# A change to a kernel

A Trainium2 kernel in raw Bass. Each change is traced through the code before it is run; then its result is given, and at the end why.

## The kernel

This version passes the check below. Parts that the changes do not touch are left out, as marked.

~~~python
from contextlib import ExitStack
import concourse.bass as bass
from concourse import mybir
F32 = mybir.dt.float32
F32R = mybir.dt.float32r
I32 = mybir.dt.int32
ALU = mybir.AluOpType
ACT = mybir.ActivationFunctionType
AX = mybir.AxisListType.X
P = 128
NEG = -1e30
SLOPE = 0.2
EPS = 1e-5
def at_least(eng, sem, value):
    if not isinstance(value, int) or value > 0:
        eng.wait_ge(sem, value)
def pause(eng, sem, value, own):
    if not isinstance(value, int) or value > 0:
        eng.wait_ge(sem, value)
        eng.sem_inc(own, 1)
class Steps:
    def __init__(self, eng, sem, per):
        self.eng, self.sem, self.per, self.base, self.k = eng, sem, per, 0, 0
# ... lines 24 to 29 stand in the diff
    def wait(self):
        self.eng.wait_ge(self.sem, self.base + self.k)
def graph_net(nc, x, adj, w_proj, w_att, b_att, attn_w, attn_b, w1, b1, w2, b2, g1, beta1, g2, beta2, out):
    B, N, D = x.shape
    H, K2 = w_att.shape
    HK = K2 // 2
    L, _, F = w1.shape
    NT = B * N // P
    GPT = P // N
    KD = D // P
    CF = F // P
    TG = 4
    NG = NT // TG
    TOK = TG * P
    QG = 4
    LAPS = NG // QG
    SLOTS = L * QG
    WC = D + 2 * H
    HC = HK + 1
    RING = 2
# ... lines 50 to 54 left out
    def row(ap, n):
        return ap.rearrange("(a n) -> a n", a=1).broadcast_to([P, n])
    ctx = ExitStack()
    with ctx:
        def sb(name, shape, dt=F32, where=None):
            return (where or ctx).enter_context(nc.sbuf_tensor(name, shape, dt))
        def sem(name):
            return ctx.enter_context(nc.semaphore(name))
        bank = [ctx.enter_context(nc.psum_tensor(f"bank{i}", [P, 512], F32)) for i in range(8)]
        ident = sb("ident", [P, P])
        node_of = sb("node_of", [P, N])
        same_graph = sb("same_graph", [P, P])
        minus_half = sb("minus_half", [P, TG])
        w1_hi, w1_lo = (sb(n, [P, L, KD, F], F32R) for n in ("w1_hi", "w1_lo"))
        w2_hi, w2_lo = (sb(n, [P, L, CF, D], F32R) for n in ("w2_hi", "w2_lo"))
        b1_col = sb("b1_col", [P, L, CF])
        g1_row = sb("g1_row", [P, L, D])
# ... lines 72 to 74 left out
        with first:
# ... lines 76 to 124 left out
            HEAD, LAG = 16, 10
# ... lines 126 to 148 left out
            def _(sp):
# ... lines 150 to 159 left out
                with nc.allow_non_contiguous_dma(reason="small columns, broadcast rows"):
                    for k in range(KD):
                        sp.dma_start(wcat[:, k, 0:D], w_proj[k * P:(k + 1) * P, :]).then_inc(s_cat, 16)
                    for i in range(2):
                        sp.dma_start(watt_row[:, i], w_att[:, i * HK:(i + 1) * HK].rearrange("(a h) k -> a h k", a=1)
                                     .broadcast_to([P, H, HK])).then_inc(s_cat, 16)
# ... lines 166 to 186 left out
            def _(pe):
                def step(tau, t):
                    if isinstance(tau, int) and tau < 2 * L:
# ... lines 190 to 193 left out
                        for c in range(half * CF // 2, (half + 1) * CF // 2):
                            for k in range(KD):
                                mm = pe.matmul(bank[7][:, H * HC + l * CF + c:H * HC + l * CF + c + 1],
                                               raw[:, l, k * F + c * P:k * F + (c + 1) * P], beta1_col[:, l, k:k + 1],
                                               start=(k == 0), stop=(k == KD - 1))
                        mm.then_inc(s_bias, 1)
# ... lines 200 to 208 left out
                    if has(T):
# ... lines 210 to 213 left out
                        for k in range(KD):
                            mm = pe.transpose(bank[r % 2][:, k * P:(k + 1) * P], hrelu[:, r % 2, k * P:(k + 1) * P], ident[:])
                        mm.then_inc(q_tr, 1)
                    T, r = tau - 8, (t - 8)
                    if has(T):
# ... lines 219 to 223 left out
                        for h in range(H):
                            mm = pe.matmul(bank[7][:, h * HC:(h + 1) * HC], weights_T[:, r % 2, h, :],
                                           xh[:, r % 4, h, :], start=True, stop=True)
                        mm.then_inc(q_ag, 1)
                    T, r = tau - 7, (t - 7)
                    if has(T):
                        pe.wait_ge(q_e, 2 * T + 2)
                        at_least(pe, q_ev, 2 * T)
                        for h in range(H):
                            mm = pe.transpose(bank[5 + h // 4][:, (h % 4) * P:(h % 4 + 1) * P], weights[:, h, :], ident[:])
                        mm.then_inc(q_wt, 1)
                    T, r = tau - 3, (t - 3)
                    if has(T):
# ... lines 237 to 242 left out
                        for k in range(KD):
                            for p, (a, w) in enumerate(((hT_hi, wcat_hi), (hT_hi, wcat_lo), (hT_lo, wcat_hi))):
                                mm = pe.matmul(bank[2 + r % 2][:, 0:WC], a[:, r % 2, k * P:(k + 1) * P], w[:, k, :],
# ... lines 246 to 249 left out
            def _(act):
# ... lines 251 to 256 left out
                def step(tau, t):
# ... lines 258 to 274 left out
                    if has(T):
                        act.wait_ge(q_nmr, T + 1)
                        at_least(act, q_tr, T - 1)
                        act.activation(hrelu[:, r % 2, :], xin[:, T % XR, :], ACT.Relu,
                                       bias=nmr[:, r % 4, 0:1], scale=rstd[:, r % 4, 0:1]).then_inc(q_h, 1)
# ... lines 280 to 287 left out
                    if has(T):
                        act.wait_ge(q_wt, T + 1)
                        at_least(act, q_ag, T - 1)
                        for b in range(2):
                            act.copy(weights_T[:, r % 2, 4 * b:4 * b + 4, :].rearrange("p h i -> p (h i)"),
                                     bank[5 + b][:]).then_inc(q_ev, 1)
                    T, r = tau - 10, (t - 10)
                    if has(T):
# ... lines 296 to 298 left out
                        act.activation(x_act[:, T % 8, :],
                                       x_res[:, T % 8, :], ACT.Relu,
                                       bias=nmr[:, (r + 1) % 4, 1:2], scale=rstd[:, (r + 1) % 4, 1:2]).then_inc(q_act, 1)
# ... lines 302 to 310 left out
                    if isinstance(tau, int) and tau == HEAD - 1:
                        act.wait_ge(s_w2, 16 * L)
                        act.sem_inc(s_ready, 1)
                steps(act, step)
            @blk.gpsimd
            def _(pool):
                pool.memset(ident[:], 0.0).then_inc(s_fill, 1)
                pool.memset(node_of[:], 0.0).then_inc(s_fill, 1)
                pool.memset(minus_half[:], -0.5).then_inc(s_const, 1)
# ... lines 320 to 328 left out
                def step(tau, t):
                    S, r = tau - 1, (t - 1)
                    if counted(S):
                        pool.wait_ge(q_mv, S + 1)
                        at_least(pool, q_act, S - 12)
                        pool.tensor_tensor(rstd[:, r % 4, :], vare[:, r % 4, :], minus_half[:, 0:2], ALU.pow).then_inc(q_rs, 1)
                    T, r = tau - 6, (t - 6)
                    if has(T):
                        pool.wait_ge(q_msk, T + 1)
                        at_least(pool, q_d, T)
                        pool.tensor_tensor(scored[:], masked[:], a_src[:, r % 4, :].unsqueeze(2).broadcast_to([P, H, N]),
                                           ALU.add).then_inc(q_sc, 1)
# ... lines 341 to 350 left out
                    if has(T):
                        pool.wait_ge(q_asd, 2 * T + 2)
                        at_least(pool, q_bc, T - 1)
                        pool.tensor_tensor(dst_diag[:, r % 2], node_of[:].unsqueeze(1).broadcast_to([P, H, N]),
                                           a_dst[:, r % 4, :].unsqueeze(2).broadcast_to([P, H, N]), ALU.mult).then_inc(q_diag, 1)
                    T, r = tau - 8, (t - 8)
                    if has(T):
# ... lines 358 to 360 left out
                        pool.tensor_tensor(x_res[:, T % 8, :], headout[:], xin[:, T % XR, :], ALU.add).then_inc(q_res, 1)
# ... lines 362 to 365 left out
            def _(dve):
# ... lines 367 to 370 left out
                dve.wait_ge(s_cat, 16 * (KD + 2))
                done = 0
                for k in range(KD):
                    for i in range(2):
                        if done:
                            dve.wait_ge(s_su, done)
                        dve.tensor_tensor(prod[:], wcat[:, k, 0:D].rearrange("p (h k) -> p h k", h=H), watt_row[:, i],
                                          ALU.mult).then_inc(s_su, 1)
                        dve.wait_ge(s_su, done + 1)
                        dve.tensor_reduce(wcat[:, k, D + i * H:D + (i + 1) * H], prod[:], AX, ALU.add).then_inc(s_su, 1)
# ... lines 381 to 387 left out
                score = Steps(dve, q_vs, 4)
                heads = Steps(dve, q_vh, 2)
                def step(tau, t):
                    scores = tau - 6
                    if has(scores):
                        dve.wait_ge(q_ne, scores + 1)
                        dve.wait_ge(q_bc, scores + 1)
                        at_least(dve, q_sc, scores)
                        dve.tensor_tensor(masked[:], bank[4][:].rearrange("p (h j) -> p h j", h=H),
                                          no_edge[:].unsqueeze(1).broadcast_to([P, H, N]), ALU.add).then_inc(q_msk, 1)
                    S, s = tau - 1, (t - 1)
                    if counted(S):
                        dve.wait_ge(q_mean, S + 1)
                        dve.tensor_scalar(vare[:, s % 4].unsqueeze(2), mv[:, s % 4, :, 1:2], EPS, None, ALU.add).then_inc(q_mv, 1)
                    if has(tau):
                        if t % 4 == 0:
                            pause(dve, q_ld, 32 * (tau // 4 + 1), q_own)
                        dve.bn_stats(stats[:, 0, :], xin[:, tau % XR, :]).then_inc(q_s0, 1)
                    if has(scores):
                        score.unit(scores)
                        dve.wait_ge(q_msk, scores + 1)
# ... lines 409 to 415 left out
                    if isinstance(tau, int) and tau == 2 * L:
                        dve.wait_ge(s_bias, 2 * L)
                        dve.tensor_tensor(b1_col[:].rearrange("p l c -> p (l c)"), bank[7][:, H * HC:H * HC + L * CF],
                                          b1_raw[:].rearrange("p l c -> p (l c)"), ALU.add).then_inc(s_b1, 1)
# ... lines 420 to 425 left out
                    if has(scores):
                        score.wait()
                        score.done(dve.tensor_tensor(top_s[:], top[:], a_src[:, (t - 6) % 4, :], ALU.add))
                    if counted(S):
                        dve.wait_ge(q_rs, S + 1)
                        dve.scalar_tensor_tensor(nmr[:, s % 4].unsqueeze(2), mv[:, s % 4, :, 0:1], -1.0,
                                                 rstd[:, s % 4].unsqueeze(2), ALU.mult, ALU.mult).then_inc(q_nmr, 1)
                    if has(tau - 9):
                        pause(dve, q_res, tau - 8, q_own)
                        dve.bn_stats(stats[:, 1, :], x_res[:, (tau - 9) % 8, :]).then_inc(q_s1, 1)
                    if has(T):
                        heads.wait()
# ... lines 438 to 441 left out
                    if has(tau):
                        pause(dve, q_s0, tau + 1, q_own)
                        last = dve.bn_aggr(mv[:, t % 4, 0, :], stats[:, 0, :])
                    if has(tau - 9):
                        pause(dve, q_s1, tau - 8, q_own)
                        last = dve.bn_aggr(mv[:, t % 4, 1, :], stats[:, 1, :])
                    if counted(tau):
                        last.then_inc(q_mean, 1)
                    T = tau - 5
                    if has(T):
                        dve.tensor_scalar(no_edge[:], adjin[:, T % XR, :], 0.0, NEG, ALU.is_le, ALU.mult).then_inc(q_ne, 1)
                    if has(scores):
                        score.wait()
                        score.done(dve.scalar_tensor_tensor(top_l[:], top_s[:], SLOPE, top_s[:], ALU.mult, ALU.max))
                        dve.wait_ge(q_sc, scores + 1)
                        score.done(dve.scalar_tensor_tensor(leaky[:], scored[:], SLOPE, scored[:], ALU.mult, ALU.max))
                    T, r = tau - 4, (t - 4)
                    if has(T):
# ... lines 460 to 465 left out
                        dve.tensor_tensor(a_src[:, r % 4, :], X[:, D:D + H], batt_row[:], ALU.add).then_inc(q_asd, 1)
                        dve.tensor_copy(a_dst[:, r % 4, :], X[:, D + H:D + 2 * H]).then_inc(q_asd, 1)
                    if has(scores):
                        score.wait()
                        at_least(dve, q_e, 2 * scores)
                        dve.tensor_tensor(shifted[:], leaky[:], top_l[:].unsqueeze(2).broadcast_to([P, H, N]),
                                          ALU.subtract).then_inc(q_d, 1)
                    if splits_w1(tau):
                        part = tau - FIRST_PART
                        l, q = part // 4, part % 4
                        high, low = (w[:, l].rearrange("p c f -> p (c f)")[:, q * W1P:(q + 1) * W1P] for w in (w1_hi, w1_lo))
                        dve.wait_ge(s_whi, part + 1)
                        dve.scalar_tensor_tensor(low, raw[:, l, q * W1P:(q + 1) * W1P], g1_col[:, l, q // 2:q // 2 + 1],
                                                 high.bitcast(F32), ALU.mult, ALU.subtract).then_inc(s_wlo, 1)
                steps(dve, step)
        second = ExitStack()
        with second:
            c1_row, g2_row, beta2_row = (sb(n, [P, L, D], where=second) for n in ("c1_row", "g2_row", "beta2_row"))
            x_cur = sb("x_cur", [P, QG, TG, D], where=second)
            x_fin = sb("x_fin", [P, 2, TG, D], where=second)
            adj_raw = sb("adj_raw", [P, QG, TG, N], I32, where=second)
            mask = sb("mask", [P, QG, TG, N], where=second)
            mask_sum = sb("mask_sum", [P, TG, N], where=second)
            dots = sb("dots", [P, D], where=second)
            s_src, s_dst = (sb(n, [P, TG], where=second) for n in ("s_src", "s_dst"))
            src_b = sb("src_b", [P, TG], where=second)
            diag2 = sb("diag2", [P, TG, N], where=second)
            masked2, scored2, leaky2, shifted2 = (sb(n, [P, TG, N], where=second)
                                                  for n in ("masked2", "scored2", "leaky2", "shifted2"))
            top2, top2_s, top2_l = (sb(n, [P, TG], where=second) for n in ("top2", "top2_s", "top2_l"))
# ... lines 496 to 521 stand in the diff
            s_atT, s_atk, s_agg = sem("attn_T_ready"), sem("attn_T_kept"), sem("aggregated")
            s_inv, s_u, s_sta, s_mva = sem("row_sums"), sem("residual_a"), sem("a_stats"), sem("a_mean_var")
            s_rsa, s_nma, s_n = sem("a_rstd"), sem("a_shift"), sem("n_ready")
            s_nT, s_nhi, s_nlo, s_base = sem("nT"), sem("nT_hi_ready"), sem("nT_lo_ready"), sem("base_ready")
            s_b, s_g2, s_c1 = sem("bias_rows_loaded"), sem("g2_rows_loaded"), sem("c1_row_made")
            b2_row = y_tok[:, 0, 0:L, :]
            blk = second.enter_context(nc.Block())
            def slots(eng, before, some, after):
                before()
                some(0, range(1), False)
                with eng.Fori(0, LAPS - 1) as i:
                    some(i, range(1, SLOTS + 1), False)
                some(LAPS - 1, range(1, SLOTS), True)
# ... lines 535 to 540 stand in the diff
                    n = lap * QG + g
                    sp.dma_start(x_cur[:, g], act_d[:, bass.ts(n, TG), :]).then_inc(s_in[g], 16)
                    sp.dma_start(adj_raw[:, g], adj_v[:, bass.ts(n, TG), :]).then_inc(s_in[g], 16)
                def load_res(lap, g):
                    n = lap * QG + g
                    sp.dma_start(x_fin[:, g % 2], res_d[:, bass.ts(n, TG), :]).then_inc(s_res[g % 2], 16)
                def before():
                    load(0, 0)
                    with nc.allow_non_contiguous_dma(reason="broadcast rows"):
                        for dst, src, done in ((c1_row[:], beta1, s_b), (b2_row, b2, s_b),
                                               (g2_row[:], g2, s_g2), (beta2_row[:], beta2, s_g2)):
                            sp.dma_start(dst.rearrange("p l d -> p (l d)"),
                                         row(src.rearrange("l d -> (l d)"), L * D)).then_inc(done, 16)
# ... lines 554 to 557 left out
                def refill(i, g, last):
                    if not last:
                        pause(sp, s_u, TG * (i * SLOTS + (L - 1) * QG + g + 1), s_own_sp)
                        load(i + 1, g)
                def put_out(i, g, last):
# ... lines 563 to 568 left out
                    elif not last:
                        load_res(i + 1, g - 2)
                def lap(i, last):
                    for g in range(3):
                        refill(i, g, last)
                    put_out(i, 0, last)
                    refill(i, 3, last)
                    for g in range(1, QG):
                        put_out(i, g, last)
                before()
                with sp.Fori(0, LAPS - 1) as i:
                    lap(i, False)
# ... lines 581 to 589 stand in the diff
                    pe.wait_ge(s_at, GPT * (V + 1))
                    for t in range(TG):
                        mm = pe.transpose(ATT_T[:, t * P:(t + 1) * P], attn[:, t, :], ident[:])
                    mm.then_inc(s_atT, 1)
                def aggregate(V, s):
                    l, g = layer_group(s)
                    pe.wait_ge(s_atk, V + 1)
                    for t in range(TG):
                        mm = pe.matmul(AGG[t // 2][:, (t % 2) * D:(t % 2 + 1) * D], attn_T[:, t, :], x_cur[:, g, t, :],
                                       start=True, stop=True)
                    mm.then_inc(s_agg, 1)
                def turn_n(V, s):
                    for k in range(KD):
# ... lines 603 to 628 stand in the diff
                def before():
                    spread(0, 0)
                    turn_attn(0, 0)
                    aggregate(0, 0)
                    spread(1, 1)
                    turn_n(0, 0)
# ... lines 635 to 665 stand in the diff
                        act.activation(y_tok[:, par, t, :], y_tok[:, par, t, :], ACT.Identity, bias=nm_f[:, t:t + 1],
                                       scale=rs_f[:, t:t + 1]).then_inc(s_yn, 1)
                def exp(V, s):
                    act.wait_ge(s_sh, V + 1)
                    at_least(act, s_atT, V)
                    for g in range(GPT):
                        act.activation(attn[g * N:(g + 1) * N, :, g * N:(g + 1) * N],
                                       shifted2[g * N:(g + 1) * N], ACT.Exp).then_inc(s_at, 1)
                def keep_attn(V, s):
                    act.wait_ge(s_atT, V + 1)
                    at_least(act, s_agg, V)
                    act.copy(attn_T[:].rearrange("p t i -> p (t i)"), ATT_T[:]).then_inc(s_atk, 1)
# ... lines 678 to 684 stand in the diff
                        act.wait_ge(s_nT, KD * V + k + 1)
                        act.copy(nT_hi[:, s % 2, k, :], NT_B[k][:]).then_inc(s_nhi, 1)
                def before():
                    act.wait_ge(s_zero, 1)
                    exp(0, 0)
                    keep_attn(0, 0)
                    norm_n(0, 0)
                    split_n(0, 0)
                    exp(1, 1)
# ... lines 694 to 709 stand in the diff
                def after(U):
                    norm_y(U, (SLOTS - 1) % 2, range(TG))
                slots(act, before, some, after)
            @blk.gpsimd
# ... lines 714 to 731 stand in the diff
                        pool.wait_ge(s_x, 2 * U + 6)
                        pool.wait_ge(s_res[g % 2], 16 * (i * (QG // 2) + g // 2 + 1))
                        pool.tensor_tensor(x_fin[:, g % 2], x_fin[:, g % 2], y, ALU.add).then_inc(s_fin, 1)
# ... lines 735 to 782 stand in the diff
                        dve.wait_ge(s_fin, i * QG + s + 1 - (L - 1) * QG)
# ... lines 784 to 804 stand in the diff
                    if ts[0] == 0:
                        if l == 0:
                            dve.wait_ge(s_in[g], 32 * (i + s // SLOTS + 1))
                        else:
                            dve.wait_ge(s_x, 2 * (V - QG) + 6)
                    for t in ts:
                        for j, dst in enumerate((s_src, s_dst)):
                            n = 2 * t + j
                            at_least(dve, s_dots, 8 * V + n)
                            dve.tensor_tensor_reduce(dots[:], x_cur[:, g, t, :], att_row[:, l, j, :], 1.0, 0.0,
                                                     ALU.mult, ALU.add, dst[:, t:t + 1]).then_inc(s_dots, 1)
                def diagonal(i, s):
                    l, g = layer_group(s)
                    V = i * SLOTS + s
                    dve.wait_ge(s_dots, 2 * TG * (V + 1))
                    at_least(dve, s_spread, V)
                    dve.tensor_tensor(diag2[:], node_of[:].unsqueeze(1).broadcast_to([P, TG, N]),
                                      s_dst[:].unsqueeze(2).broadcast_to([P, TG, N]), ALU.mult).then_inc(s_dg, 1)
                    score.unit(V)
                    score.done(dve.tensor_scalar(src_b[:], s_src[:], attb_row[:, l:l + 1], None, ALU.add))
                    if l == 0:
                        score.done(dve.tensor_tensor(mask_sum[:], adj_raw[:, g], node_of[:].unsqueeze(1).broadcast_to([P, TG, N]),
                                                     ALU.add))
                        score.wait()
                        score.done(dve.tensor_scalar(mask[:, g], mask_sum[:], 0.0, NEG, ALU.is_le, ALU.mult))
                        score.wait()
                    else:
                        score.k += 2
                        dve.sem_inc(s_sc, 2)
# ... lines 834 to 839 stand in the diff
                                                 ALU.add))
                    score.wait()
                    score.done(dve.tensor_reduce(top2[:], masked2[:], AX, ALU.max))
                    dve.tensor_tensor(scored2[:], masked2[:], src_b[:].unsqueeze(2).broadcast_to([P, TG, N]),
                                      ALU.add).then_inc(s_scd, 1)
                    score.wait()
                    score.done(dve.tensor_tensor(top2_s[:], top2[:], src_b[:], ALU.add))
                    dve.wait_ge(s_scd, 2 * V + 1)
                    dve.scalar_tensor_tensor(leaky2[:], scored2[:], SLOPE, scored2[:], ALU.mult, ALU.max).then_inc(s_scd, 1)
                    score.wait()
                    score.done(dve.scalar_tensor_tensor(top2_l[:], top2_s[:], SLOPE, top2_s[:], ALU.mult, ALU.max))
                    score.wait()
                    dve.wait_ge(s_scd, 2 * V + 2)
# ... lines 853 to 861 stand in the diff
                    l, g = layer_group(s)
# ... lines 863 to 940 stand in the diff
_OUTS = [((128, 64, 256), 'float32')]
def kernel(**inputs):
    import numpy as _np
    import concourse.bacc as _bacc
    from concourse import mybir as _mybir
# ... lines 946 to 959 left out
~~~

## The check

Each version is built for the chip and then run in the instruction-level simulator with its race detector on. The run must end, and the outputs must be finite and agree with the reference within bounds. A version can fail by a data race, a semaphore race, a deadlock, NaN or inf, wrong values, a read of memory that it has not written, or a refusal by the build. The simulator fills memory that was never written with NaN and refuses most reads of bytes that still belong to an earlier tile.

## Change 1, to the kernel above

~~~diff
--- before.py
+++ after.py
@@ -24,6 +24,9 @@
     def unit(self, n):
         assert self.k in (0, self.per), self.k
         self.base, self.k = n * self.per, 0
+    def resume(self, n, k):
+        assert self.k in (k, self.per), self.k
+        self.base, self.k = n * self.per, k
     def done(self, instruction):
         self.k += 1
         instruction.then_inc(self.sem, 1)
@@ -496,26 +499,27 @@
             attn = sb("attn", [P, TG, P], where=second)
             attn_T = sb("attn_T", [P, TG, P], where=second)
             row_sum, row_inv = (sb(n, [P, TG], where=second) for n in ("row_sum", "row_inv"))
-            n_tok = sb("n_tok", [P, TG, D], where=second)
+            n_tok = sb("n_tok", [P, 2, TG, D], where=second)
             nT_hi, nT_lo = (sb(n, [P, 2, KD, TOK], F32R, where=second) for n in ("nT_hi", "nT_lo"))
-            base = sb("base", [P, 2, TG, D], where=second)
-            hid = sb("hid", [P, RING, TOK], where=second)
-            hid_hi, hid_lo = (sb(n, [P, RING, TOK], F32R, where=second) for n in ("hid_hi", "hid_lo"))
+            HRING = 3
+            hid_hi, hid_lo = (sb(n, [P, HRING, TOK], F32R, where=second) for n in ("hid_hi", "hid_lo"))
             y_tok = sb("y_tok", [P, 2, TG, D], where=second)
             st_a, st_f = (sb(n, [P, TG, 6], where=second) for n in ("st_a", "st_f"))
             mv_a, mv_f = (sb(n, [P, TG, 2], where=second) for n in ("mv_a", "mv_f"))
-            ve_a, ve_f, rs_a, rs_f, nm_a, nm_f = (sb(n, [P, TG], where=second)
-                                                  for n in ("ve_a", "ve_f", "rs_a", "rs_f", "nm_a", "nm_f"))
-            HID, FF = (bank[0], bank[1]), (bank[2], bank[3])
-            SPREAD, ATT_T = bank[4], bank[5]
+            ve_a, ve_f, ng_a, ng_f = (sb(n, [P, TG], where=second) for n in ("ve_a", "ve_f", "ng_a", "ng_f"))
+            rs_a, rs_f, nm_a, nm_f = (sb(n, [P, TG], where=second) for n in ("rs_a", "rs_f", "nm_a", "nm_f"))
+            HID, FF = (bank[0], bank[1], bank[4]), (bank[2], bank[3])
+            SPREAD = ATT_T = bank[5]
             AGG = NT_B = (bank[6], bank[7])
+            LAG = 2
             s_in = [sem(f"group_loaded{g}") for g in range(QG)]
             s_res = [sem(f"res_loaded{i}") for i in range(2)]
             s_out = [sem(f"group_stored{i}") for i in range(2)]
             s_own, s_own_sp, s_zero, s_scd = sem("vector_paused"), sem("sync_paused"), sem("attn_zeroed"), sem("scores_leaky")
-            s_hid, s_gelu, s_split, s_ff = sem("hidden"), sem("gelu"), sem("hidden_split"), sem("ff_chunk")
+            s_hid, s_gelu, s_hi, s_split, s_ff = sem("hidden"), sem("gelu"), sem("hidden_hi"), sem("hidden_split"), sem("ff_chunk")
             s_y = sem("ff_read")
             s_stf, s_mvf, s_rsf, s_nmf, s_yn = sem("y_stats"), sem("y_mean_var"), sem("y_rstd"), sem("y_shift"), sem("y_norm")
+            s_vef, s_vea = sem("y_var_eps"), sem("a_var_eps")
             s_x, s_fin = sem("x_new"), sem("out_ready")
             s_dots, s_dg = sem("dots_done"), sem("dst_diagonal")
             s_spread, s_sc, s_sh, s_at = sem("dst_spread"), sem("score_steps"), sem("shifted_ready"), sem("attn_ready")
@@ -535,6 +539,8 @@
                 after((LAPS - 1) * SLOTS + SLOTS - 1)
             def layer_group(s):
                 return s % SLOTS // QG, s % QG
+            def ahead(s, last):
+                return [not last or s + n < SLOTS for n in (1, 2, 3)]
             @blk.sync
             def _(sp):
                 def load(lap, g):
@@ -581,9 +587,9 @@
                 lap(LAPS - 1, True)
             @blk.tensor
             def _(pe):
-                pe.sem_inc(s_ff, RING)
                 def spread(V, s):
                     pe.wait_ge(s_dg, V + 1)
+                    at_least(pe, s_atk, V)
                     pe.matmul(SPREAD[:, 0:TG * N], same_graph[:], diag2[:].rearrange("p t j -> p (t j)"),
                               start=True, stop=True).then_inc(s_spread, 1)
                 def turn_attn(V, s):
@@ -603,26 +609,27 @@
                         if k == 0:
                             pe.wait_ge(s_n, TG * (V + 1))
                         for t in range(TG):
-                            mm = pe.transpose(NT_B[k][:, t * P:(t + 1) * P], n_tok[:, t, k * P:(k + 1) * P], ident[:])
+                            mm = pe.transpose(NT_B[k][:, t * P:(t + 1) * P], n_tok[:, s % 2, t, k * P:(k + 1) * P], ident[:])
                         mm.then_inc(s_nT, 1)
                 def hidden(U, s, c):
                     l, g = layer_group(s)
                     if c == 0:
                         pe.wait_ge(s_nlo, KD * (U + 1))
-                    pe.wait_ge(s_gelu, CF * U + c + 1)
+                    at_least(pe, s_split, CF * U + c - 2)
                     for k in range(KD):
                         for p, (w, a) in enumerate(((w1_hi, nT_hi), (w1_hi, nT_lo), (w1_lo, nT_hi))):
-                            mm = pe.matmul(HID[c % 2][:], w[:, l, k, c * P:(c + 1) * P], a[:, s % 2, k, :],
+                            mm = pe.matmul(HID[(CF * s + c) % 3][:], w[:, l, k, c * P:(c + 1) * P], a[:, s % 2, k, :],
                                            start=(k == 0 and p == 0), stop=(k == KD - 1 and p == 2))
                     mm.then_inc(s_hid, 1)
                 def output(U, s, c):
                     l, g = layer_group(s)
+                    r = (CF * s + c) % HRING
                     pe.wait_ge(s_split, CF * U + c + 1)
                     if c == 0:
-                        pe.wait_ge(s_y, TG * U + TG)
+                        at_least(pe, s_y, TG * U)
                     for t in range(TG):
                         for p, (a, w) in enumerate(((hid_hi, w2_hi), (hid_hi, w2_lo), (hid_lo, w2_hi))):
-                            mm = pe.matmul(FF[t // 2][:, (t % 2) * D:(t % 2 + 1) * D], a[:, c % RING, t * P:(t + 1) * P],
+                            mm = pe.matmul(FF[t // 2][:, (t % 2) * D:(t % 2 + 1) * D], a[:, r, t * P:(t + 1) * P],
                                            w[:, l, c, :], start=(c == 0 and t % 2 == 0 and p == 0),
                                            stop=(c == CF - 1 and p == 2), skip_group_check=True)
                     mm.then_inc(s_ff, 1)
@@ -635,31 +642,33 @@
                 def some(i, which, last):
                     for s in which:
                         U = i * SLOTS + s
-                        nxt, nxt2 = not last or s + 1 < SLOTS, not last or s + 2 < SLOTS
+                        nxt, nxt2, nxt3 = ahead(s, last)
                         for c in range(CF):
                             hidden(U, s, c)
+                            if c >= LAG:
+                                output(U, s, c - LAG)
                             if nxt and c == 0:
                                 turn_attn(U + 1, s + 1)
-                            if c >= 2:
-                                output(U, s, c - 2)
-                            if nxt and c == CF - 1:
+                            if nxt and c == 1:
+                                aggregate(U + 1, s + 1)
+                            if nxt2 and c == 2:
+                                spread(U + 2, s + 2)
+                            if nxt and c == 5:
                                 turn_n(U + 1, s + 1)
-                            if nxt and c == 2:
-                                aggregate(U + 1, s + 1)
-                            if nxt2 and c == 4:
-                                spread(U + 2, s + 2)
-                        output(U, s, CF - 2)
-                        output(U, s, CF - 1)
+                        for c in range(CF - LAG, CF):
+                            output(U, s, c)
                 slots(pe, before, some, lambda U: None)
             @blk.scalar
             def _(act):
-                act.sem_inc(s_gelu, 2)
                 def gelu(U, s, c):
                     l, g = layer_group(s)
+                    h = HID[(CF * s + c) % 3]
                     act.wait_ge(s_hid, CF * U + c + 1)
-                    act.wait_ge(s_ff, CF * U + c + 1)
-                    act.activation(hid[:, c % RING, :], HID[c % 2][:], ACT.Gelu, bias=b1_col[:, l, c:c + 1])
-                    act.activation(hid_hi[:, c % RING, :], HID[c % 2][:], ACT.Gelu, bias=b1_col[:, l, c:c + 1]).then_inc(s_gelu, 1)
+                    act.activation(h[:], h[:], ACT.Gelu, bias=b1_col[:, l, c:c + 1]).then_inc(s_gelu, 1)
+                def high(U, s, c):
+                    act.wait_ge(s_gelu, CF * U + c + 1)
+                    at_least(act, s_ff, CF * U + c + 1 - HRING)
+                    act.copy(hid_hi[:, (CF * s + c) % HRING, :], HID[(CF * s + c) % 3][:]).then_inc(s_hi, 1)
                 def norm_y(U, par, ts):
                     for t in ts:
                         act.wait_ge(s_nmf, U + 1)
@@ -678,7 +687,7 @@
                 def norm_n(V, s):
                     act.wait_ge(s_nma, V + 1)
                     for t in range(TG):
-                        act.activation(n_tok[:, t, :], n_tok[:, t, :], ACT.Identity, bias=nm_a[:, t:t + 1],
+                        act.activation(n_tok[:, s % 2, t, :], n_tok[:, s % 2, t, :], ACT.Identity, bias=nm_a[:, t:t + 1],
                                        scale=rs_a[:, t:t + 1]).then_inc(s_n, 1)
                 def split_n(V, s):
                     for k in range(KD):
@@ -694,16 +703,17 @@
                 def some(i, which, last):
                     for s in which:
                         U = i * SLOTS + s
-                        nxt, nxt2 = not last or s + 1 < SLOTS, not last or s + 2 < SLOTS
+                        nxt, nxt2, nxt3 = ahead(s, last)
                         for c in range(CF):
                             gelu(U, s, c)
                             if nxt and c == 0:
                                 keep_attn(U + 1, s + 1)
+                            high(U, s, c)
                             if s > 0 and c in (2, 3):
                                 norm_y(U - 1, (s - 1) % 2, range(2 * c - 4, 2 * c - 2))
-                            if nxt and c == 6:
+                            if nxt and c == 4:
                                 norm_n(U + 1, s + 1)
-                            if nxt and c == CF - 1:
+                            if nxt and c == 5:
                                 split_n(U + 1, s + 1)
                         if nxt2:
                             exp(U + 2, s + 2)
@@ -714,18 +724,13 @@
             def _(pool):
                 pool.sem_inc(s_fin, 2)
                 pool.sem_inc(s_x, 4)
-                def rstd_of(dst, src, wait, count, done):
-                    pool.wait_ge(wait, count)
-                    pool.tensor_tensor(dst[:], src[:], minus_half[:], ALU.pow).then_inc(done, 1)
-                def post(i, s, nxt):
+                def post(i, s):
                     l, g = layer_group(s)
                     U = i * SLOTS + s
                     pool.wait_ge(s_yn, TG * (U + 1))
                     y = y_tok[:, s % 2]
                     xg = x_cur[:, g] if l < L - 1 else y
                     pool.tensor_tensor(xg, y, g2_row[:, l].unsqueeze(1).broadcast_to([P, TG, D]), ALU.mult).then_inc(s_x, 1)
-                    if nxt:
-                        rstd_n(U + 2)
                     pool.wait_ge(s_x, 2 * U + 5)
                     pool.tensor_tensor(xg, xg, beta2_row[:, l].unsqueeze(1).broadcast_to([P, TG, D]), ALU.add).then_inc(s_x, 1)
                     if l == L - 1:
@@ -735,48 +740,58 @@
                 def make_base(V, s):
                     l, g = layer_group(s)
                     pool.wait_ge(s_n, TG * (V + 1))
-                    pool.tensor_tensor(base[:, s % 2], n_tok[:], g1_row[:, l].unsqueeze(1).broadcast_to([P, TG, D]),
+                    pool.wait_ge(s_nT, KD * (V + 1))
+                    base = n_tok[:, s % 2]
+                    pool.tensor_tensor(base, base, g1_row[:, l].unsqueeze(1).broadcast_to([P, TG, D]),
                                        ALU.mult).then_inc(s_base, 1)
                     pool.wait_ge(s_base, 2 * V + 1)
-                    pool.tensor_tensor(base[:, s % 2], base[:, s % 2], c1_row[:, l].unsqueeze(1).broadcast_to([P, TG, D]),
+                    pool.tensor_tensor(base, base, c1_row[:, l].unsqueeze(1).broadcast_to([P, TG, D]),
                                        ALU.add).then_inc(s_base, 1)
-                def rstd_n(V):
-                    rstd_of(rs_a, ve_a, s_mva, (TG + 1) * (V + 1), s_rsa)
-                def rstd_y(U):
-                    rstd_of(rs_f, ve_f, s_mvf, (TG + 1) * (U + 1), s_rsf)
+                def scale_n(V):
+                    pool.wait_ge(s_vea, V + 1)
+                    at_least(pool, s_n, TG * V)
+                    pool.tensor_tensor(rs_a[:], ve_a[:], minus_half[:], ALU.pow).then_inc(s_rsa, 1)
+                    pool.wait_ge(s_rsa, V + 1)
+                    pool.tensor_tensor(nm_a[:], ng_a[:], rs_a[:], ALU.mult).then_inc(s_nma, 1)
+                def scale_y(U):
+                    pool.wait_ge(s_vef, U + 1)
+                    at_least(pool, s_yn, TG * U)
+                    pool.tensor_tensor(rs_f[:], ve_f[:], minus_half[:], ALU.pow).then_inc(s_rsf, 1)
+                    pool.wait_ge(s_rsf, U + 1)
+                    pool.tensor_tensor(nm_f[:], ng_f[:], rs_f[:], ALU.mult).then_inc(s_nmf, 1)
                 def before():
                     pool.wait_ge(s_b, 32)
                     pool.tensor_tensor(c1_row[:], c1_row[:], b2_row, ALU.add).then_inc(s_c1, 1)
-                    rstd_n(0)
+                    scale_n(0)
                     pool.wait_ge(s_c1, 1)
-                    make_base(0, 0)
                     pool.wait_ge(s_g2, 32)
                 def some(i, which, last):
                     for s in which:
-                        U, nxt = i * SLOTS + s, not last or s + 1 < SLOTS
+                        U = i * SLOTS + s
+                        nxt, nxt2, nxt3 = ahead(s, last)
+                        make_base(U, s)
                         if s > 0:
-                            rstd_y(U - 1)
-                            post(i, s - 1, nxt)
-                        elif nxt:
-                            rstd_n(U + 1)
+                            scale_y(U - 1)
                         if nxt:
-                            make_base(U + 1, s + 1)
+                            scale_n(U + 1)
+                        if s > 0:
+                            post(i, s - 1)
                 def after(U):
-                    rstd_y(U)
-                    post(LAPS - 1, SLOTS - 1, False)
+                    scale_y(U)
+                    post(LAPS - 1, SLOTS - 1)
                 slots(pool, before, some, after)
             @blk.vector
             def _(dve):
                 dve.memset(attn[:], 0.0).then_inc(s_zero, 1)
-                dve.sem_inc(s_y, TG)
                 score = Steps(dve, s_sc, 7)
-                def split(U, c):
-                    dve.wait_ge(s_gelu, CF * U + c + 3)
-                    dve.tensor_tensor(hid_lo[:, c % RING, :], hid[:, c % RING, :], hid_hi[:, c % RING, :].bitcast(F32),
+                def low(U, s, c):
+                    r = (CF * s + c) % HRING
+                    dve.wait_ge(s_hi, CF * U + c + 1)
+                    dve.tensor_tensor(hid_lo[:, r, :], HID[(CF * s + c) % 3][:], hid_hi[:, r, :].bitcast(F32),
                                       ALU.subtract).then_inc(s_split, 1)
                 def take_y(i, s):
                     U = i * SLOTS + s
-                    dve.wait_ge(s_ff, CF * (U + 1) + RING)
+                    dve.wait_ge(s_ff, CF * (U + 1))
                     dve.wait_ge(s_base, 2 * U + 2)
                     dve.wait_ge(s_x, 2 * U + 2)
                     if 0 <= s - 2 - (L - 1) * QG:
@@ -784,21 +799,20 @@
                     elif s < 2:
                         dve.wait_ge(s_fin, i * QG + s + 1)
                     for t in range(TG):
-                        dve.tensor_tensor(y_tok[:, s % 2, t, :], FF[t // 2][:, (t % 2) * D:(t % 2 + 1) * D], base[:, s % 2, t, :],
+                        dve.tensor_tensor(y_tok[:, s % 2, t, :], FF[t // 2][:, (t % 2) * D:(t % 2 + 1) * D], n_tok[:, s % 2, t, :],
                                           ALU.add).then_inc(s_y, 1)
                 def stats_y(U, s):
                     for t in range(TG):
-                        dve.wait_ge(s_y, TG * (U + 1) + t + 1)
+                        dve.wait_ge(s_y, TG * U + t + 1)
                         dve.bn_stats(st_f[:, t, :], y_tok[:, s % 2, t, :]).then_inc(s_stf, 1)
+                def spread_y(U):
+                    at_least(dve, s_nmf, U)
                     pause(dve, s_stf, TG * U + TG, s_own)
                     for t in range(TG):
                         dve.bn_aggr(mv_f[:, t, :], st_f[:, t, :]).then_inc(s_mvf, 1)
-                    dve.wait_ge(s_mvf, (TG + 1) * U + TG)
-                    dve.tensor_scalar(ve_f[:].unsqueeze(2), mv_f[:, :, 1:2], EPS, None, ALU.add).then_inc(s_mvf, 1)
-                def shift_y(U, s):
-                    dve.wait_ge(s_rsf, U + 1)
-                    dve.scalar_tensor_tensor(nm_f[:].unsqueeze(2), mv_f[:, :, 0:1], -1.0, rs_f[:].unsqueeze(2),
-                                             ALU.mult, ALU.mult).then_inc(s_nmf, 1)
+                    dve.wait_ge(s_mvf, TG * U + TG)
+                    dve.tensor_scalar(ng_f[:].unsqueeze(2), mv_f[:, :, 0:1], -1.0, None, ALU.mult)
+                    dve.tensor_scalar(ve_f[:].unsqueeze(2), mv_f[:, :, 1:2], EPS, None, ALU.add).then_inc(s_vef, 1)
                 def dots_of(i, s, ts):
                     l, g = layer_group(s)
                     V = i * SLOTS + s
@@ -834,6 +848,7 @@
                 def scores(i, s):
                     l, g = layer_group(s)
                     V = i * SLOTS + s
+                    score.resume(V, 3)
                     score.wait()
                     dve.wait_ge(s_spread, V + 1)
                     score.done(dve.tensor_tensor(masked2[:], SPREAD[:, 0:TG * N].rearrange("p (t j) -> p t j", t=TG), mask[:, g],
@@ -853,9 +868,10 @@
                     at_least(dve, s_at, GPT * V)
                     dve.tensor_tensor(shifted2[:], leaky2[:], top2_l[:].unsqueeze(2).broadcast_to([P, TG, N]),
                                       ALU.subtract).then_inc(s_sh, 1)
-                def sums(V):
+                def row_sums(V):
                     dve.wait_ge(s_at, GPT * (V + 1))
                     dve.tensor_reduce(row_sum[:], attn[:], AX, ALU.add).then_inc(s_inv, 1)
+                def row_invs(V):
                     dve.wait_ge(s_inv, 2 * V + 1)
                     dve.reciprocal(row_inv[:], row_sum[:]).then_inc(s_inv, 1)
                 def residual(i, s):
@@ -863,78 +879,81 @@
                     V = i * SLOTS + s
                     dve.wait_ge(s_agg, V + 1)
                     dve.wait_ge(s_inv, 2 * V + 2)
-                    at_least(dve, s_nT, KD * V)
-                    at_least(dve, s_base, 2 * V - 1)
                     for t in range(TG):
-                        dve.scalar_tensor_tensor(n_tok[:, t, :], AGG[t // 2][:, (t % 2) * D:(t % 2 + 1) * D], row_inv[:, t:t + 1],
-                                                 x_cur[:, g, t, :], ALU.mult, ALU.add).then_inc(s_u, 1)
-                def stats_n(V):
+                        dve.scalar_tensor_tensor(n_tok[:, s % 2, t, :], AGG[t // 2][:, (t % 2) * D:(t % 2 + 1) * D],
+                                                 row_inv[:, t:t + 1], x_cur[:, g, t, :], ALU.mult, ALU.add).then_inc(s_u, 1)
+                def stats_n(V, s):
                     for t in range(TG):
                         dve.wait_ge(s_u, TG * V + t + 1)
-                        dve.bn_stats(st_a[:, t, :], n_tok[:, t, :]).then_inc(s_sta, 1)
+                        dve.bn_stats(st_a[:, t, :], n_tok[:, s % 2, t, :]).then_inc(s_sta, 1)
+                def spread_n(V):
+                    at_least(dve, s_nma, V)
                     pause(dve, s_sta, TG * V + TG, s_own)
                     for t in range(TG):
                         dve.bn_aggr(mv_a[:, t, :], st_a[:, t, :]).then_inc(s_mva, 1)
-                    dve.wait_ge(s_mva, (TG + 1) * V + TG)
-                    dve.tensor_scalar(ve_a[:].unsqueeze(2), mv_a[:, :, 1:2], EPS, None, ALU.add).then_inc(s_mva, 1)
-                def shift_n(V):
-                    dve.wait_ge(s_rsa, V + 1)
-                    dve.scalar_tensor_tensor(nm_a[:].unsqueeze(2), mv_a[:, :, 0:1], -1.0, rs_a[:].unsqueeze(2),
-                                             ALU.mult, ALU.mult).then_inc(s_nma, 1)
+                    dve.wait_ge(s_mva, TG * V + TG)
+                    dve.tensor_scalar(ng_a[:].unsqueeze(2), mv_a[:, :, 0:1], -1.0, None, ALU.mult)
+                    dve.tensor_scalar(ve_a[:].unsqueeze(2), mv_a[:, :, 1:2], EPS, None, ALU.add).then_inc(s_vea, 1)
                 def split_n(V, s):
                     for k in range(KD):
                         dve.wait_ge(s_nhi, KD * V + k + 1)
                         dve.tensor_tensor(nT_lo[:, s % 2, k, :], NT_B[k][:], nT_hi[:, s % 2, k, :].bitcast(F32),
                                           ALU.subtract).then_inc(s_nlo, 1)
                 def before():
-                    for V in range(2):
-                        dots_of(0, V, range(TG))
-                        diagonal(0, V)
-                        scores(0, V)
-                        if V == 0:
-                            sums(0)
-                            residual(0, 0)
-                            stats_n(0)
-                            shift_n(0)
+                    dots_of(0, 0, range(TG))
+                    diagonal(0, 0)
+                    scores(0, 0)
+                    dots_of(0, 1, range(TG))
+                    diagonal(0, 1)
+                    row_sums(0)
+                    row_invs(0)
+                    residual(0, 0)
+                    stats_n(0, 0)
+                    spread_n(0)
+                    scores(0, 1)
                     split_n(0, 0)
+                    dots_of(0, 2, range(TG))
+                    diagonal(0, 2)
                 def some(i, which, last):
                     for s in which:
                         U = i * SLOTS + s
-                        nxt, nxt2 = not last or s + 1 < SLOTS, not last or s + 2 < SLOTS
+                        nxt, nxt2, nxt3 = ahead(s, last)
                         if s > 0:
                             take_y(i, s - 1)
-                        if nxt2:
-                            dots_of(i, s + 2, range(0, 2))
-                        split(U, 0)
+                        if nxt:
+                            row_sums(U + 1)
                         if s > 0:
                             stats_y(U - 1, s - 1)
-                        split(U, 1)
+                        if nxt:
+                            row_invs(U + 1)
                         if s > 0:
-                            shift_y(U - 1, s - 1)
-                        if nxt2:
-                            dots_of(i, s + 2, range(2, 4))
-                            diagonal(i, s + 2)
-                        split(U, 2)
+                            spread_y(U - 1)
+                        low(U, s, 0)
+                        low(U, s, 1)
                         if nxt:
-                            sums(U + 1)
                             residual(i, s + 1)
-                        split(U, 3)
+                            stats_n(U + 1, s + 1)
+                        low(U, s, 2)
                         if nxt:
-                            stats_n(U + 1)
-                        split(U, 4)
-                        if nxt:
-                            shift_n(U + 1)
+                            spread_n(U + 1)
+                        low(U, s, 3)
                         if nxt2:
                             scores(i, s + 2)
-                        split(U, 5)
-                        split(U, 6)
-                        split(U, 7)
+                        low(U, s, 4)
+                        low(U, s, 5)
                         if nxt:
                             split_n(U + 1, s + 1)
+                        low(U, s, 6)
+                        if nxt3:
+                            dots_of(i, s + 3, range(0, 2))
+                        low(U, s, 7)
+                        if nxt3:
+                            dots_of(i, s + 3, range(2, 4))
+                            diagonal(i, s + 3)
                 def after(U):
                     take_y(LAPS - 1, SLOTS - 1)
                     stats_y(U, SLOTS - 1)
-                    shift_y(U, SLOTS - 1)
+                    spread_y(U)
                 slots(dve, before, some, after)
 _INS = ['x', 'adj', 'L0_gnn_W_proj', 'L0_gnn_W_att', 'L0_gnn_b_att', 'L1_gnn_attn_w', 'L1_gnn_attn_b', 'L1_gnn_W1',
         'L1_gnn_b1', 'L1_gnn_W2', 'L1_gnn_b2', 'L1_gnn_g1', 'L1_gnn_beta1', 'L1_gnn_g2', 'L1_gnn_beta2']
~~~

### Trace

1. Hunks in order.
 - `Steps.resume` sets base and k.
 - Buffers: `n_tok` gains a second half; `base` and `hid` go; `hid_hi/lo` have 3 slots; `ng_a/ng_f` are new.
 - Banks: HID is 0, 1, 4; SPREAD and ATT_T share bank 5. New: `s_hi, s_vef, s_vea`, and `LAG = 2`.
 - `ahead` looks 3 slots forward.
 - PE: `spread` waits `s_atk`; `hidden`/`output` use mod 3; order is moved; the `s_ff` head start goes.
 - ACT: gelu in place in PSUM, then `high` copies; the `s_gelu` head start goes.
 - Pool: `make_base` works in place in `n_tok`; `scale_n/scale_y` also make the shifts.
 - DVE: `low`, `spread_y/n`, split sums, dots three slots ahead; the `s_y` head start and two waits in `residual` go.

2. `Steps`. Is any assert hit? In `before`, diagonal(0) leaves k=3, scores(0) resumes at 3 and reaches 7 (masked2, top2, top2_s, top2_l); diagonal(1) sees 7; scores(1) sees 3; diagonal(2) leaves 3. Each trip does scores(s+2), then diagonal(s+3), entering and leaving with k=3. The loop body restates its base in `resume(V, 3)`, so no stale symbol crosses the loop edge. For l>0, `sem_inc(s_sc, 2)` may precede src_b's increment, but the wait is for base+3, which needs both.

3. Space and L. CF is 8 (`low(U, s, 7)` ends the set) and D=256, so F=1024. The four weight tensors cost 32 KiB per layer. With L=3 the printed persistent tensors plus `att_row` come to about 108.9 KB, and `second` to 98304 plus a few hundred bytes: about 207.5 KB against about 212,800. The old layout was 4096 more. L=4 would exceed the limit, and b2_row allows at most TG=4. The new small tiles cost tens of bytes while the large ones shrink by 4096 (24576 to 20480), so space gets looser.

4. `(CF * s + c) % 3` uses s, while the waits count with U. Do they agree over laps? This needs CF*SLOTS = 32L divisible by 3. For L=3 it is 96, so slot s=12 of trip i and s=1 of trip i+1 continue the ring. L itself is in an unshown shape; the tight byte total of step 3, with a hidden ring held at 2, points to 3. For L=2 the ring would break, and this remains a residual risk.

5. HID ring, n = 8U+c. `hidden` waits `s_split >= n-2`, so low(n-3) has read the bank; its `s_hi` wait puts high(n-3) earlier. `high` waits `s_ff >= n-2`, so output(n-3) has read the slot; `low` follows `s_hi`. At n=0..2 the waits vanish and slots are fresh. Gelu in place is fp32 in PSUM, legal on ScalarE; `high` waits `s_gelu`, and `low` reads only after `s_hi`, so ACT and DVE are never together in a bank. `low` has one PSUM input, which VectorE allows.

6. FF. output(U,0) waits `s_y >= 4U`, i.e. take_y(U-1) complete. take_y waits `s_ff >= 8(U+1)`, and stats_y waits 4U+t+1: the `s_ff` and `s_y` head starts were removed consistently. The first write in each bank has start set; the Trainium skill states in the PSUM page that the second column range then overwrites on clear bits.

7. Bank 5. spread(V) waits `s_atk >= V`, so keep_attn(V-1) has read ATT_T. turn_attn(V) waits exp(V), which follows `s_sh`, which follows the read of SPREAD. spread(1) in PE's `before` comes after aggregate(0), which waits `s_atk` 1; no cycle.

8. Banks 6 and 7. aggregate(U+1) at c=1 waits only `s_atk`; can split_n(U) still be reading? hidden(U,0), earlier on PE, waited `s_nlo >= 2(U+1)`, which closes it. turn_n(U+1) waits `s_n`, which follows residual's reads.

9. `n_tok`, with two waits dropped from `residual`. residual(U+1) writes the half of U-1. take_y(U-1), earlier on DVE, waited `s_base >= 2U`, and make_base waited both `s_n` and `s_nT`, covering norm, transposes and both Pool writes. take_y's own reads finish before stats_y passes its `s_y` waits. Closed.

10. Statistics. scale_n(V) waits `s_vea`, then reads `ng_a`, whose DVE write has no increment. Is it finished? The next DVE op, writing ve_a, carries `s_vea`. The VectorE page states the next op does not start until the pipe is empty, while warning that this start gap is no visibility fence. The signal here is the later op's completion on a strict FIFO engine, so ng_a precedes it by a whole instruction. That is the thinnest order in the change. Overwrites: spread_n waits `s_nma >= V`, and scale_n waits `s_n >= 4V`; the y side matches with `s_nmf` and `s_yn`.

11. attn. exp(V+1) overwrites attn; row_sums(V) precedes scores(V+1) on DVE, with the `s_inv` wait between, so `s_sh` proves it read. attn_T is kept by `s_agg`; diag2 by `s_spread`. src_b, s_src and s_dst are rewritten only after their DVE readers in that queue, with `score.wait` between.

12. Deadlock, middle trip U. DVE needs exp(U+1) for row_sums, issued at ACT's trip U-1. low 0 and 1 need only hidden 0 and 1. residual needs aggregate at PE c=1, needing keep_attn at ACT c=0, needing turn_attn at PE c=0: available. scores(U+2) needs spread at PE c=2, behind output(0), needing low 0: available; its `s_dg` came at trip U-1. norm_n at ACT c=4 needs Pool scale_n, needing spread_n after low 2. Pool reaches it after make_base(U) and scale_y(U-1), the latter fed before low 0. PE turn_n at c=5 sits after output(3), whose low 3 precedes scores. DVE split_n after low 5 needs ACT split_n after high 5; hidden 5 was issued ahead of turn_n. No cycle.

13. Dots three ahead. dots(s+3) for l>0 waits `s_x >= 2(s-1)+6`, i.e. post(s-1). Post needs norm_y(s-1) at ACT c=2,3; DVE reaches dots after low 6. Met. At the lap edge, dots of slots 12..15 need loads whose `s_u` waits are residuals 8..11, issued by trip 10; the group 3 reload also stands behind put_out(0), whose body is not shown but whose slot 8 result comes at trip 9.

14. First and last trips. Before: ACT norm_n(0) needs scale_n(0), fed by spread_n(0) before scores(1); scores(1) needs spread(1), needing diagonal(1), issued earlier. The last lap stops through `ahead`; `after` runs take_y, spread_y, scale_y, norm_y, post in agreement. `LAG` rebinds the earlier 10 only after `with first` has ended.

15. Weighing: every reuse traced has a closing wait, and no cycle or uninitialised read appears. Riskiest new access: Pool's read of `ng_a`, closed by `.then_inc(s_vea, 1)` on the following DVE op. Next is the mod 3 index, resting on L=3. The forecast is a pass.

Verdict before the run: it passes the check (chance of passing: 83 in 100).

### Result

The version passed the check. It also gave the right result on a Trainium2 chip.

## Why change 1 passed

A near version failed with a data race:

~~~text
RaceCondition: Single-core race (core 0)
READ(masked2) without proper synchronization with prior op WRITE(masked2) which is DVE instruction #2167, but this READ is only synchronized with DVE instructions through #2163.
Prior Instruction I-11189 : DVE TensorTensor wait:S[dst_spread]>=R[DVE_tmp_11186] out=[dt.float32@masked2_set:[[256, 128], [1, 256]]] in=[dt.float32@bank5_set:[[512, 128], [1, 256]], dt.float32@mask_set+768:[[1024, 128], [1, 256]]] op=AluOpType.add  update:S[score_steps]++1
[cut]
~~~

From that version to this one:

~~~diff
--- before.py
+++ after.py
@@ -25,4 +25,7 @@
         assert self.k in (0, self.per), self.k
         self.base, self.k = n * self.per, 0
+    def resume(self, n, k):
+        assert self.k in (k, self.per), self.k
+        self.base, self.k = n * self.per, k
     def done(self, instruction):
         self.k += 1
@@ -804,6 +807,6 @@
                         dve.bn_stats(st_f[:, t, :], y_tok[:, s % 2, t, :]).then_inc(s_stf, 1)
                 def spread_y(U):
+                    at_least(dve, s_nmf, U)
                     pause(dve, s_stf, TG * U + TG, s_own)
-                    at_least(dve, s_nmf, U)
                     for t in range(TG):
                         dve.bn_aggr(mv_f[:, t, :], st_f[:, t, :]).then_inc(s_mvf, 1)
@@ -846,4 +849,5 @@
                     l, g = layer_group(s)
                     V = i * SLOTS + s
+                    score.resume(V, 3)
                     score.wait()
                     dve.wait_ge(s_spread, V + 1)
@@ -884,6 +888,6 @@
                         dve.bn_stats(st_a[:, t, :], n_tok[:, s % 2, t, :]).then_inc(s_sta, 1)
                 def spread_n(V):
+                    at_least(dve, s_nma, V)
                     pause(dve, s_sta, TG * V + TG, s_own)
-                    at_least(dve, s_nma, V)
                     for t in range(TG):
                         dve.bn_aggr(mv_a[:, t, :], st_a[:, t, :]).then_inc(s_mva, 1)
~~~

The new order moves `diagonal(i, s + 3)` after `scores(i, s + 2)`, so from slot 2 on a slot's `diagonal` and `scores` no longer share a trip. `Steps` keeps its base as a Python value set when the code is built. The peeled trip 0 ends with `diagonal(0, 3)`, whose `score.unit(3)` leaves base 21. The first `scores` built inside `Fori` is slot 3 with a runtime `i`. `score.resume(V, 3)` restates its base as V * 7 with `V = i * SLOTS + s`.

Without that line, that code keeps the constant 21 in every lap. The wait after `masked2` is written is then for 25. That is right for `i` = 0, but met long before in later laps, where 7V + 4 is needed.

The near version's message fits. The write waits on a register, so V is symbolic, and `mask_set+768` is 3 × 256, group 3. It names the unsynchronized `masked2` write. The reader is likely the `tensor_reduce` into `top2`, which the message does not name. The lap is not named either. The other lines that differ move the waits on `s_nmf` and `s_nma`, which do not order `masked2`.

The rule, an ordering wait between write and read, comes from the message. The VectorE page agrees that same-engine order does not make a read after a write safe. The near version on a chip: not run.

The trace in hindsight. The forecast was right. Step 2 decided it: "no stale symbol crosses the loop edge".

False or incomplete details:
- Step 2, "Each trip does scores(s+2), then diagonal(s+3)": the last lap's final three trips run no `diagonal`, and the final two no `scores`.
- Step 10, "the next op does not start until the pipe is empty": the VectorE page adds that an op not held starts earlier, and equal start quadrants do not hold it.
- Step 11, "with `score.wait` between" for `s_dst`: its reader increments `s_dg`; `score.wait` covers it through the later `src_b` op, and the `s_spread` wait orders it too. Likewise the `scored2` op, a reader of `src_b`, increments `s_scd`; `score.wait` covers it through the later `top2_s` op, and the waits on `s_scd` order it too.
- Step 12, "low 0 and 1 need only hidden 0 and 1": on ACT `high(U, s, 0)` stands behind `keep_attn(U + 1, s + 1)`, which waits for `turn_attn(U + 1, s + 1)`. This adds no cycle, since that transpose follows hidden 0 and needs only `exp(U + 1)` from the trip before.

The value L = 3 was inferred from a byte total, as the shape that gives L is not printed; the pass supports it, since the ring needs 32L divisible by 3. The body of `put_out` stayed unseen. The `ng_a` order passed the simulator and gave a right result on the chip.

To carry over. When a reordering splits a step counter's set-up and use across trips of a runtime loop, check that the counter's base is restated from the loop's own index before its first wait in the body, since a base left from a peeled trip is right only for the first lap.
